# A change to a kernel

A Trainium2 kernel in raw Bass. Each change is traced through the code before it is run; then its result is given, and at the end why.

## The inputs

The reference program's inputs, by name, type and shape:

~~~text
x: float32 [8, 100, 128]
ctx_1024: float32 [8, 1444, 128]
ctxb_2048x8: float32 [8, 1444, 8]
mask_1x1xSxS2_bk0: bool [1, 1, 100, 1444]
g_xattn: float32 [2]
g_ffn: float32 [2]
L0_xattn_Wq: float32 [128, 128]
L0_xattn_bq: float32 [128]
L0_xattn_Wk: float32 [128, 128]
L0_xattn_bk: float32 [128]
L0_xattn_Wv: float32 [128, 128]
L0_xattn_bv: float32 [128]
L0_xattn_Wo: float32 [128, 128]
L0_xattn_bo: float32 [128]
L0_ffn_gate_weight: float32 [64, 128]
L0_ffn_e_bias: float32 [64]
L0_ffn_w1: float32 [64, 64, 128]
L0_ffn_w2: float32 [64, 128, 64]
L0_ffn_w3: float32 [64, 64, 128]
L0_ffn_shared_gate: float32 [128, 128]
L0_ffn_shared_up: float32 [128, 128]
L0_ffn_shared_down: float32 [128, 128]
L1_xattn_Wq: float32 [128, 128]
L1_xattn_bq: float32 [128]
L1_xattn_Wk: float32 [128, 128]
L1_xattn_bk: float32 [128]
L1_xattn_Wv: float32 [128, 128]
L1_xattn_bv: float32 [128]
L1_xattn_Wo: float32 [128, 128]
L1_xattn_bo: float32 [128]
L1_ffn_router_w: float32 [8, 128]
L1_ffn_gate_w: float32 [8, 352, 128]
L1_ffn_up_w: float32 [8, 352, 128]
L1_ffn_down_w: float32 [8, 128, 352]
~~~

## The kernel

This version passes the check below. Parts that the changes do not touch are left out, as marked.

~~~python
from contextlib import ExitStack
import concourse.bass as bass
from concourse import mybir
F32 = mybir.dt.float32
F32R = mybir.dt.float32r
BF16 = mybir.dt.bfloat16
U8 = mybir.dt.uint8
ALU = mybir.AluOpType
ACT = mybir.ActivationFunctionType
AX = mybir.AxisListType.X
B, S, D = 8, 100, 128
NK = 1444
KEY_TILE = 121
KEY_TILES = -(-NK // KEY_TILE)
LAST_ROWS = NK - (KEY_TILES - 1) * KEY_TILE
NKP = KEY_TILES * KEY_TILE
H, DH, G, J = 16, 8, 4, 4
HQ = H * S
GQ = J * S
# ... lines 20 to 22 left out
SCALE = float(DH) ** -0.5
BIG = 1e30
EPS = 1e-5
TOK = B * S
HALF = TOK // 2
HB = B // 2
# ... lines 29 to 38 left out
MAX_W = 482
MAX_STARTS = [0, MAX_W, NK - MAX_W]
MAX_PAIR, MAX_THIRD, MAX_CHUNK = range(3)
MAX_QUADS = [[q for j in range(J) for q in ((MAX_PAIR, j, 0), (MAX_PAIR, j, 2), (MAX_THIRD, j, 2))],
             [(MAX_CHUNK, j, c) for j in range(J) for c in range(3)]]
QUADS = len(MAX_QUADS[0])
QUADS_AHEAD = 2
ROW_SLOT = QUADS - QUADS_AHEAD
# ... lines 47 to 59 stand in the diff
            "xnT1a_0", "xnT1a_1", "logits0a", "xnT1b", "logits0b", "ranks", "wT0", "moe_sum0", "y0_0", "y0_1", "xnT2_0", "xnT2_1", "q1_0", "q1_1",
            "xnT3a_0", "xnT3a_1", "logits1a", "xnT3b", "logits1b", "wT1", "moe_sum1", "y1_0", "y1_1"]
ACT_STEPS = ["root0", "xnT0_0", "xnT0_1", "tanh", "energy_exp",
             "root1a", "xnT1a_0", "xnT1a_1", "router0a", "root1b", "xnT1b", "router0b", "wT0", "yT0",
             "root2", "xnT2_0", "xnT2_1",
             "root3a", "xnT3a_0", "xnT3a_1", "root3b", "xnT3b", "router1", "wT1", "yT1"]
PE_MARK = {name: i + 1 for i, name in enumerate(PE_STEPS)}
ACT_MARK = {name: i + 1 for i, name in enumerate(ACT_STEPS)}
def flamingo(nc, a, out, scratch):
    with ExitStack() as ctx:
        def sb(name, shape, dt=F32):
            return ctx.enter_context(nc.sbuf_tensor(name, shape, dt))
        def sem(name):
            return ctx.enter_context(nc.semaphore(name))
        ident = sb("ident", [128, 128])
# ... lines 75 to 80 stand in the diff
        ones_f = sb("ones_f", [128, 128])
        zero_b = sb("zero_b", [128, 512], BF16)
        tie_mask = sb("tie_mask", [100, 8, 8])
        gates = sb("gates", [128, 4])
        tgates = sb("tgates", [128, 4])
# ... lines 86 to 98 left out
        xnT = sb("xnT", [128, TOK])
        stats = sb("stats", [100, B, 6])
        mv = sb("mv", [100, B, 2])
        rstd = sb("rstd", [100, B])
        var = sb("var", [100, B])
# ... lines 104 to 112 stand in the diff
        egate = sb("egate", [KEY_TILE, B * KEY_TILES])
        ctxT = [sb(f"ctxT{i}", [128, NKP]) for i in range(2)]
        khi = [sb(f"khi{i}", [128, NK], F32R) for i in range(2)]
        klo = [sb(f"klo{i}", [128, NK], F32R) for i in range(2)]
        kst = [sb(f"kst{i}", [128, G, NK], F32R) for i in range(2)]
        vraw = [sb(f"vraw{i}", [KEY_TILE, V_PER, 128]) for i in range(2)]
        vaug = [sb(f"vaug{i}", [128, KEY_TILES, H * 9 + 24]) for i in range(2)]
        qsel = sb("qsel", [128, G, TOK], F32R)
        qhi = sb("qhi", [128, TOK], F32R)
        qlo = sb("qlo", [128, TOK], F32R)
        qst = [sb(f"qst{i}", [128, HQ], F32R) for i in range(2)]
        qbd = [sb(f"qbd{i}", [128, GQ], F32R) for i in range(2)]
        mx_part = sb("mx_part", [128, H * 3])
        rowmax = sb("rowmax", [100, 128])
        mrow = sb("mrow", [H, S], F32R)
        junk = sb("junk", [100, 2, 2, MAX_W], BF16)
        probs = [sb(f"probs{i}", [KEY_TILE, HQ]) for i in range(2)]
        oraw = sb("oraw", [128, GQ])
        rden = sb("rden", [100, H])
# ... lines 132 to 157 left out
        w_hi = [over(qst[k // 2], k % 2 * 768, [128, 3, 128], F32R) for k in range(RING)]
        w_lo = [over(qst[k // 2], k % 2 * 768 + 384, [128, 3, 128], F32R) for k in range(RING)]
# ... lines 160 to 170 left out
        ps = ctx.enter_context(nc.psum_tensor("ps", [128, 2, 512], F32))
        pm = ctx.enter_context(nc.psum_tensor("pm", [128, 4, 512], F32))
        po = ctx.enter_context(nc.psum_tensor("po", [128, 512], F32))
        pc = ctx.enter_context(nc.psum_tensor("pc", [128, 512], F32))
        first_k_bank = [pc[:], pm[:, 2, :], pm[:, 3, :]]
        first_v_bank = [pm[:, 0, :], pm[:, 1, :], po[:]]
        logits_of = {"a": pm[:, 0, :], "b": pm[:, 1, :]}
        logits_at = pm[:, 0, :]
        consts_early = sem("consts_early")
# ... lines 180 to 185 stand in the diff
        pe_done = sem("pe_done")
        pool_init = sem("pool_init")
        A = [dict((n, sem(f"{n}{l}")) for n in (
            "scores_ready", "probs_ready", "pv_done", "oraw_ready", "chunk_ready", "max_taken", "tail_ready",
            "khi_ready", "klo_ready", "vraw_ready", "v_written", "qstack_ready", "qbd_ready", "mrow_ready",
            "maxrow_ready", "kproj_done", "vproj_done", "onorm_ready", "onormT_ready", "tail_step", "rowmax_ready")) for l in range(2)]
        for l in range(2):
            for n in ("ctx_in", "kstack_in", "mrow_in"):
                A[l][n] = [sem(f"{n}{l}_{i}") for i in range(2)]
            A[l]["qsel_in"] = sem(f"qsel_in{l}")
        M = [dict((n, sem(f"m{n}{l}")) for n in (
            "gate_ready", "up_ready", "silu_done", "prod_done", "weighted", "h_high", "h_low", "w_high", "w_low",
            "down_done", "w_out")) for l in range(2)]
        for l in range(2):
            M[l]["w_in"] = [sem(f"w_in{l}_{i}") for i in range(RING)]
            M[l]["wb_in"] = [sem(f"wb_in{l}_{i}") for i in range(RING)]
        out_done = sem("out_done")
        block = ctx.enter_context(nc.Block())
        marks = {}
        @block.vector
        def _(dve):
            n = [0]
            def step(ins, name=None):
                n[0] += 1
                ins.then_inc(dve_done, 1)
                dve.wait_ge(dve_done, n[0])
                if name:
                    marks[name] = n[0]
            def several(instructions, name=None):
                for ins in instructions:
                    n[0] += 1
                    ins.then_inc(dve_done, 1)
                dve.wait_ge(dve_done, n[0])
                if name:
                    marks[name] = n[0]
            def layer_norm(p, part=""):
                b0, b1 = PARTS.get(part, (0, B))
                several(nc.vector.bn_stats(stats[:, b, :], xres[:, b, :]) for b in range(b0, b1))
                several(nc.vector.bn_aggr(mv[:, b, :], stats[:, b, :]) for b in range(b0, b1))
# ... lines 225 to 228 left out
                step(nc.vector.tensor_tensor(f, r, r, ALU.mult))
                step(nc.vector.tensor_tensor(f, f, v, ALU.mult))
                step(nc.vector.tensor_scalar(f, f, -0.5, 1.5, ALU.mult, ALU.add))
                step(nc.vector.tensor_tensor(r, r, f, ALU.mult))
                for lo in range(b0, b1, HB):
                    several((nc.vector.tensor_scalar(xn[:, b, :], xres[:, b, :], mv[:, b, 0:1], rstd[:, b:b + 1],
                                                     ALU.subtract, ALU.mult) for b in range(lo, min(lo + HB, b1))),
                            f"xn{p}{part}_{(lo - b0) // HB}")
            def first_k_low(l):
                for c, (lo, w) in enumerate(CHUNKS):
                    dve.wait_ge(A[l]["khi_ready"], c + 1)
                    nc.vector.scalar_tensor_tensor(klo[0][:, lo:lo + w], first_k_bank[c][:, 0:w], bk[l][:, 0:1],
                                                   khi[0][:, lo:lo + w], ALU.add, ALU.subtract)\
                        .then_inc(A[l]["klo_ready"], 1)
# ... lines 243 to 254 stand in the diff
                    cols = slice(v * HALF, (v + 1) * HALF)
                    keep = (any_b if l == 0 else ones_f)[:, 0:S].unsqueeze(1).broadcast_to([128, HB, S])
                    dve.wait_ge(pe_done, PE_MARK[f"q{l}_{v}"])
                    step(nc.vector.scalar_tensor_tensor(q_f32[v].rearrange("p (b q) -> p b q", q=S),
                                                        ps[:, v, 0:HALF].rearrange("p (b q) -> p b q", q=S),
                                                        bq[l][:, 0:1], keep, ALU.add, ALU.mult))
                    step(nc.vector.tensor_copy(qhi[:, cols], q_f32[v]), f"qhi{l}")
                several((nc.vector.tensor_tensor(qlo[:, v * HALF:(v + 1) * HALF], q_f32[v],
                                                 qhi[:, v * HALF:(v + 1) * HALF], ALU.subtract) for v in range(2)),
                        f"q_ready{l}")
            def energy_gates():
                dve.wait_ge(energy_in, 32 * B)
                en = tmpf[0:KEY_TILE, 0:B * KEY_TILES * 8].rearrange("p (t e) -> p t e", e=8)
                step(nc.vector.scalar_tensor_tensor(en, en, -1.0, en, ALU.mult, ALU.max))
                step(nc.vector.tensor_reduce(egate[:], en, AX, ALU.add))
                step(nc.vector.tensor_scalar(egate[:], egate[:], 10.0 / 8.0, -1.0, ALU.mult, ALU.add), "energy")
# ... lines 271 to 273 left out
            several([nc.vector.memset(ones_b[:], 1.0), nc.vector.memset(ones_f[:], 1.0), nc.vector.memset(zero_b[:], 0.0),
# ... lines 275 to 277 left out
            def attention(l):
                s = A[l]
                parts = mx_part[0:S, :].rearrange("q (g j c) -> q g j c", j=J, c=3)
                def k_low(b, c):
                    lo, w = CHUNKS[c]
                    dve.wait_ge(s["khi_ready"], b * 3 + (c + 1))
                    nc.vector.scalar_tensor_tensor(klo[b % 2][:, lo:lo + w], pc[:, 0:w], bk[l][:, 0:1],
                                                   khi[b % 2][:, lo:lo + w], ALU.add, ALU.subtract)\
                        .then_inc(s["klo_ready"], 1)
                def quad_max(b, k):
# ... lines 288 to 290 left out
                    for i in range(2):
# ... lines 292 to 295 left out
                        elif kind == MAX_PAIR:
                            mask = negq[:, 0:2 * MAX_W].rearrange("q (c n) -> q c n", n=MAX_W)
                            ins = nc.vector.tensor_tensor_reduce(junk[:, i], bank, mask, 1.0, -3e38, ALU.add, ALU.max,
                                                                 parts[:, x + i, j, 0:1])
                        else:
                            for g in (2 * i, 2 * i + 1):
                                ins = nc.vector.tensor_tensor_reduce(junk[:, i, g % 2, :], pm[0:S, g, 0:MAX_W],
                                                                     negq[:, NK - MAX_W:NK], 1.0, -3e38, ALU.add, ALU.max,
                                                                     parts[:, g, j, 1:2])
                        ins.then_inc(s["max_taken"], 1)
                def row_max(b):
# ... lines 307 to 309 left out
                    nc.vector.tensor_reduce(rowmax[:, 0:H], mx_part[0:S, :].rearrange("q (h c) -> q h c", c=3)[:, :, 0:(2, 3)[l]],
                                            AX, ALU.max).then_inc(s["rowmax_ready"], 1)
                def normalise(b):
                    turned = pc[0:S, :].rearrange("q (h e) -> q h e", e=32)
                    dve.wait_ge(s["tail_ready"], 3 * b + 1)
                    nc.vector.reciprocal(rden[:].unsqueeze(2), turned[:, :, DH:DH + 1]).then_inc(s["tail_step"], 1)
                    dve.wait_ge(s["tail_step"], b * TAIL + 1)
                    nc.vector.tensor_tensor(onorm[:].rearrange("q (h d) -> q h d", d=DH), turned[:, :, 0:DH],
                                            rden[:].unsqueeze(2).broadcast_to([S, H, DH]), ALU.mult)\
# ... lines 319 to 343 left out
                step(nc.vector.tensor_scalar(wo[l][:], wo[l][:], tgates[:, l:l + 1], None, ALU.mult))
                step(nc.vector.scalar_tensor_tensor(xres[:], bo[l][0:S, :].unsqueeze(1).broadcast_to([S, B, D]),
                                                    tgates[0:S, l:l + 1], xres[:], ALU.mult, ALU.add))
# ... lines 347 to 362 left out
                dve.wait_ge(s["qstack_ready"], G * B)
# ... lines 364 to 372 left out
            def weights_low(l, u, slot):
                dve.wait_ge(M[l]["w_high"], u + 1)
                nc.vector.tensor_tensor(w_lo[slot], wts[slot][:], w_hi[slot], ALU.subtract).then_inc(M[l]["w_low"], 1)
            def experts(l):
                m = M[l]
                def hidden_low(u, v):
                    dve.wait_ge(m["h_high"], u * 2 + (v + 1))
                    nc.vector.tensor_tensor(h_lo[v], hw[v], h_hi[v], ALU.subtract).then_inc(m["h_low"], 1)
                def prod(u, v):
# ... lines 382 to 385 left out
                    nc.vector.tensor_tensor(tu[v], pm[:, 2 + v, 0:HALF], sg[v], ALU.mult)\
# ... lines 387 to 404 left out
                for v in range(2):
                    dve.wait_ge(pe_done, PE_MARK[f"y{l}_{v}"])
                    xh = xres[:, v * HB:(v + 1) * HB, :]
                    step(nc.vector.scalar_tensor_tensor(
                        xh, ps[0:S, v, :].rearrange("p (b d) -> p b d", d=D), tgates[0:S, 2 + l:3 + l], xh,
                        ALU.mult, ALU.add), f"moe_out{l}_{v}")
            def split_tokens(l, part):
# ... lines 412 to 415 left out
                step(nc.vector.tensor_tensor(x_lo[:, cols], xnT[:, cols], x_hi[:, cols], ALU.subtract), f"tokens{l}{part}")
            def route0(part):
# ... lines 418 to 427 left out
                step(nc.vector.tensor_tensor(r3(t0), r3(sc), ebias[:].unsqueeze(1).broadcast_to([100, nb, E0]), ALU.add))
                several(nc.vector.max(top8[:, b0 * NG + j, :], t0[:, j * PER_G:(j + 1) * PER_G]) for j in range(nb * NG))
                step(nc.vector.tensor_tensor(gsc[:, groups], top8[:, groups, 0], top8[:, groups, 1], ALU.add))
                best_of(g3(gsc), g3(gsel), TOP_G, b0, nb)
                step(nc.vector.tensor_tensor(r4(t1), r4(t0), gsel[:, groups].unsqueeze(2)
                                             .broadcast_to([100, nb * NG, PER_G]), ALU.mult))
                several(nc.vector.max(top8[:, b0 * NG + b, :], r3(t1)[:, b, :]) for b in range(nb))
                several(nc.vector.match_replace(r3(t0)[:, b, :], top8[:, b0 * NG + b, :], r3(t1)[:, b, :], -BIG)
                        for b in range(nb))
                step(nc.vector.tensor_scalar(sel, t0, -BIG, None, ALU.is_equal))
                several([nc.vector.tensor_copy(rsel_b[:, b0:b1, :], r3(sel)),
                         nc.vector.tensor_tensor(w, sel, sc, ALU.mult)], f"chosen{part}")
            def weights0():
# ... lines 441 to 444 left out
                step(nc.vector.tensor_scalar(rsum[:], rsum[:], ROUTE_SCALE, None, ALU.mult))
                step(nc.vector.tensor_tensor(r3(rw), r3(rw), rsum[:].unsqueeze(2).broadcast_to([100, B, E0]), ALU.mult))
                dve.wait_ge(pe_done, PE_MARK["ranks"])
                step(nc.vector.tensor_scalar(rt[1], pc[0:S, :], CAP, None, ALU.is_lt))
                step(nc.vector.tensor_tensor(rw, rw, rt[1], ALU.mult), "weights0")
            def best_of(vals, sel, top, b0, nb):
                shape = [100, nb, 8, 8]
                t0, t1 = over(xn, b0 * D, shape), over(xn, b0 * D + nb * 64, shape)
                mine, other = vals.unsqueeze(3).broadcast_to(shape), vals.unsqueeze(2).broadcast_to(shape)
                several([nc.vector.tensor_tensor(t0, other, mine, ALU.is_gt),
                         nc.vector.tensor_tensor(t1, other, mine, ALU.is_equal)])
                step(nc.vector.tensor_tensor(t1, t1, tie_mask[:].unsqueeze(1).broadcast_to(shape), ALU.mult))
# ... lines 457 to 459 left out
            def route1():
# ... lines 461 to 464 left out
                step(nc.vector.tensor_tensor(r3(lg), logits_at[0:S, 0:B * E1].rearrange("p (b e) -> p b e", e=E1),
                                             rsum[:].unsqueeze(2).broadcast_to([100, B, E1]), ALU.subtract), "logits_sub")
# ... lines 467 to 469 left out
                step(nc.vector.tensor_tensor(r3(ex), r3(ex), rsum[:].unsqueeze(2).broadcast_to([100, B, E1]), ALU.mult))
                best_of(r3(ex), r3(sl), 2, 0, B)
                step(nc.vector.tensor_tensor(rw[:, 0:B * E1], ex, sl, ALU.mult), "weights1")
            dve.wait_ge(consts_early, len(CONSTS_EARLY) * 16)
            dve.wait_ge(pool_init, 2)
# ... lines 475 to 497 left out
            experts(1)
        @block.gpsimd
        def _(pool):
            nc.gpsimd.memset(maskT_u[:, KEY_TILES - 1, :], 0).then_inc(pool_init, 1)
            nc.gpsimd.memset(tmpf[:], 1.0).then_inc(pool_init, 1)
# ... lines 503 to 511 stand in the diff
                def max_queries(b):
                    if b >= 2:
                        pool.wait_ge(s["chunk_ready"], (b - 1) * 2 * QUADS)
                    nc.gpsimd.tensor_tensor(qbd[b % 2][:].rearrange("p (j q) -> p j q", q=S),
                                            qhi[:, b * S:(b + 1) * S].unsqueeze(1).broadcast_to([128, J, S]),
                                            head4_mask[:].unsqueeze(2).broadcast_to([128, J, S]),
                                            ALU.mult).then_inc(s["qbd_ready"], 1)
                def score_queries(b, par):
                    if not (isinstance(b, int) and b < 2):
                        pool.wait_ge(s["pv_done"], b * KEY_TILES - KEY_TILES)
                    for g in range(G):
                        nc.gpsimd.tensor_tensor(
                            qst[par][0:96, g * GQ:(g + 1) * GQ].rearrange("p (j q) -> p j q", q=S),
                            qsel[0:96, g, bass.ds(b * S, S)].unsqueeze(1).broadcast_to([96, J, S]),
                            head_mask[0:96, :].unsqueeze(2).broadcast_to([96, J, S]),
                            ALU.mult).then_inc(s["qstack_ready"], 1)
                def values(b, c, par):
# ... lines 529 to 533 left out
                    dst = vaug[par][0:KEY_TILE, c * V_PER:(c + 1) * V_PER, 0:H * 9].rearrange("p t (h e) -> p t h e", e=9)[:, :, :, 0:DH]
                    bias = bv[l][0:KEY_TILE, :].rearrange("p (h e) -> p h e", e=DH).unsqueeze(1)\
                        .broadcast_to([KEY_TILE, V_PER, H, DH])
                    nc.gpsimd.tensor_tensor(raw4 if l else dst, raw4, bias, ALU.add).then_inc(s["v_written"], 1)
                    if l == 1:
                        pool.wait_ge(s["v_written"], b * (3 * ops) + (c * ops + 1))
                        gate = egate[:, bass.ds(b * KEY_TILES + c * V_PER, V_PER)]
                        nc.gpsimd.tensor_tensor(dst, raw4, gate.unsqueeze(2).unsqueeze(3)
                                                .broadcast_to([KEY_TILE, V_PER, H, DH]), ALU.mult)\
                            .then_inc(s["v_written"], 1)
                def prep(b, par):
                    score_queries(b, par)
                    if b + 1 < B:
                        max_queries(b + 1)
                    for c in range(V_CHUNKS):
                        values(b, c, par)
                if l == 1:
# ... lines 551 to 557 stand in the diff
                max_queries(1)
                if l == 0:
                    pool.wait_ge(consts_late, len(CONSTS_LATE) * 16)
                else:
                    pool.wait_ge(dve_done, marks["gate_ready"])
                for c in range(V_CHUNKS):
                    values(0, c, 0)
                pool.wait_ge(s["qsel_in"], 3 * G * 16)
                score_queries(0, 0)
                if l == 0:
# ... lines 568 to 574 stand in the diff
                for i in range((B - 2) // 2):
                    for k in range(2):
                        prep(i * 2 + (2 + k), k)
            def experts(l):
                m = M[l]
                def weigh(u, slot):
                    pool.wait_ge(m["wb_in"][slot], landed(u, slot, RING, 16 * SPREADS[l]))
                    for v in range(2):
# ... lines 583 to 585 left out
                        nc.gpsimd.tensor_tensor(hw[v], tu[v], wb[slot][:, v * HALF:(v + 1) * HALF],
                                                ALU.mult).then_inc(m["weighted"], 1)
# ... lines 588 to 599 left out
        def _(act):
# ... lines 601 to 605 left out
            def root_all(p):
                act.wait_ge(dve_done, marks[f"var{p}"])
                step(nc.scalar.activation(rstd[:], var[:], ACT.Sqrt), f"root{p}")
            def transposed(p):
                for v in range(2):
                    act.wait_ge(pe_done, PE_MARK[f"xnT{p}_{v}"])
                    step(nc.scalar.copy(xnT[:, v * HALF:(v + 1) * HALF].rearrange("p (b q) -> p b q", q=S),
                                        ps[:, v, :].rearrange("p (b q) -> p b q", q=128)[:, :, 0:S]), f"xnT{p}_{v}")
            def part_turned(p, v):
                act.wait_ge(pe_done, PE_MARK[f"xnT{p}a_{v}"])
                b0, b1 = v * HB, min((v + 1) * HB, PARTS["a"][1])
                step(nc.scalar.copy(xnT[:, b0 * S:b1 * S].rearrange("p (b q) -> p b q", q=S),
                                    pm[:, v, 0:(b1 - b0) * 128].rearrange("p (b q) -> p b q", q=128)[:, :, 0:S]),
                     f"xnT{p}a_{v}")
            def root(p, part):
                b0, b1 = PARTS[part]
                act.wait_ge(dve_done, marks[f"var{p}{part}"])
                step(nc.scalar.activation(rstd[:, b0:b1], var[:, b0:b1], ACT.Sqrt), f"root{p}{part}")
            def rest_turned(p):
# ... lines 625 to 629 left out
                step(nc.scalar.copy(xnT[:, b0 * S:b1 * S].rearrange("p (b q) -> p b q", q=S),
                                    ps[:, 0, 0:(b1 - b0) * 128].rearrange("p (b q) -> p b q", q=128)[:, :, 0:S]),
                     f"xnT{p}b")
            def router0(part):
                b0, b1 = PARTS[part]
                act.wait_ge(pe_done, PE_MARK[f"logits0{part}"])
                step(nc.scalar.activation(rsc[:, b0 * E0:b1 * E0], logits_of[part][0:S, 0:(b1 - b0) * E0], ACT.Exp,
                                          scale=-1.0), f"router0{part}")
            def attention(l):
                s = A[l]
                def exp_group(b, t, g):
                    r, n = rows_of(t), (b * KEY_TILES + t) * G + g
# ... lines 642 to 644 left out
                    nc.scalar.activation(probs[t % 2][0:r, g * GQ:(g + 1) * GQ], ps[0:r, n % 2, 0:GQ], ACT.Exp,
                                         scale=SCALE).then_inc(s["probs_ready"], 1)
                def k_high(b, c):
# ... lines 648 to 652 left out
                    nc.scalar.activation(khi[b % 2][:, lo:lo + w], pc[:, 0:w], ACT.Identity, bias=bk[l][:, 0:1])\
                        .then_inc(s["khi_ready"], 1)
                def max_row(b):
# ... lines 656 to 658 left out
                    nc.scalar.activation(mrow[:], pc[0:H, 0:S], ACT.Identity, scale=-1.0).then_inc(s["mrow_ready"], 1)
                def v_raw(b, c):
                    act.wait_ge(s["vproj_done"], b * 3 + (c + 1))
                    act.wait_ge(s["v_written"], (b * 3 + c - 1) * (1, 2)[l])
                    nc.scalar.copy(vraw[(c + b) % 2][:].rearrange("p t n -> p (t n)"), pc[0:KEY_TILE, :])\
                        .then_inc(s["vraw_ready"], 1)
                def outputs(b):
# ... lines 666 to 668 left out
                    nc.scalar.copy(oraw[:], po[:, 0:GQ]).then_inc(s["oraw_ready"], 1)
# ... lines 670 to 695 left out
                if l == 0:
                    act.wait_ge(dve_done, marks["energy"])
                    step(nc.scalar.activation(egate[:], egate[:], ACT.Exp, scale=-1.0), "energy_exp")
# ... lines 699 to 701 left out
            def weights_high(l, u, slot):
# ... lines 703 to 706 left out
                nc.scalar.copy(w_hi[slot], wts[slot][:]).then_inc(m["w_high"], 1)
            def silu(l, u, v):
# ... lines 709 to 712 left out
                nc.scalar.activation(sg[v], ps[:, v, 0:HALF], ACT.Silu).then_inc(m["silu_done"], 1)
            def experts(l):
                m = M[l]
                def hidden_high(u, v):
# ... lines 717 to 719 left out
                    nc.scalar.copy(h_hi[v], hw[v]).then_inc(m["h_high"], 1)
# ... lines 721 to 739 left out
                step(nc.scalar.copy(yT.rearrange("p (v n) -> p v n", v=2), pm[:, 0:2, 0:HALF]), f"yT{l}")
            def first_k(l):
                for c, (lo, w) in enumerate(CHUNKS):
                    act.wait_ge(A[l]["kproj_done"], c + 1)
                    nc.scalar.activation(khi[0][:, lo:lo + w], first_k_bank[c][:, 0:w], ACT.Identity, bias=bk[l][:, 0:1])\
                        .then_inc(A[l]["khi_ready"], 1)
            def first_v(l):
                s = A[l]
                for c in range(V_CHUNKS):
                    act.wait_ge(s["vproj_done"], c + 1)
                    if c == 2:
                        act.wait_ge(s["v_written"], (1, 2)[l])
                    nc.scalar.copy(vraw[c % 2][:].rearrange("p t n -> p (t n)"), first_v_bank[c][0:KEY_TILE, :])\
                        .then_inc(s["vraw_ready"], 1)
            root_all(0)
# ... lines 755 to 760 stand in the diff
            attention(0)
            rest_turned(1)
            router0("b")
            silu(0, 0, 0)
            silu(0, 0, 1)
            act.wait_ge(pe_done, PE_MARK["wT0"])
            step(nc.scalar.copy(wT.rearrange("p (v b q) -> p v b q", v=2, q=S),
# ... lines 768 to 775 left out
            act.wait_ge(dve_done, marks["logits_sub"])
# ... lines 777 to 780 left out
            step(nc.scalar.copy(wT[0:E1, :].rearrange("p (v b q) -> p v b q", v=2, q=S),
# ... lines 782 to 784 left out
        def _(pe):
# ... lines 786 to 790 left out
            def transpose_tokens(p):
                for v in range(2):
                    pe.wait_ge(dve_done, marks[f"xn{p}_{v}"])
                    for b in range(HB):
                        mm = nc.tensor.transpose(ps[:, v, b * 128:b * 128 + S], xn[:, v * HB + b, :], ident[0:S, 0:S])
                    step(mm, f"xnT{p}_{v}")
            def queries(l):
                for v in range(2):
                    pe.wait_ge(act_done, ACT_MARK[f"xnT{2 * l}_{v}"])
                    step(nc.tensor.matmul(ps[:, v, 0:HALF], wq[l][:], xnT[:, v * HALF:(v + 1) * HALF],
# ... lines 801 to 807 left out
            def first_v(l):
                s = A[l]
                for c in range(V_CHUNKS):
                    for i in range(V_PER):
                        t = c * V_PER + i
                        mm = nc.tensor.matmul(first_v_bank[c][0:KEY_TILE, i * 128:(i + 1) * 128],
                                              ctxT[0][:, t * KEY_TILE:(t + 1) * KEY_TILE], wv[l][:],
                                              start=True, stop=True)
                    mm.then_inc(s["vproj_done"], 1)
            def turn(p, part):
                b0, b1 = PARTS[part]
                for lo in range(b0, b1, HB):
                    v = (lo - b0) // HB
                    pe.wait_ge(dve_done, marks[f"xn{p}{part}_{v}"])
                    for b in range(lo, min(lo + HB, b1)):
                        dst = pm[:, v, :] if part == "a" else ps[:, 0, :]
                        mm = nc.tensor.transpose(dst[:, (b - lo) * 128:(b - lo) * 128 + S], xn[:, b, :], ident[0:S, 0:S])
                    step(mm, f"xnT{p}{part}" + (f"_{v}" if part == "a" else ""))
            def logits(l, part):
# ... lines 827 to 829 left out
                for b in range(b0, b1):
                    dst, i = (logits_of[part], b - b0) if l == 0 else (logits_at, b)
                    mm = nc.tensor.matmul(dst[0:S, i * e:(i + 1) * e], xnT[:, b * S:(b + 1) * S], w[:],
                                          start=True, stop=True)
                step(mm, f"logits{l}{part}")
            def attention(l):
# ... lines 836 to 848 left out
                def v_chunk(b, c):
# ... lines 850 to 855 left out
                    for i in range(V_PER):
                        t = c * V_PER + i
                        mm = nc.tensor.matmul(pc[0:KEY_TILE, i * 128:(i + 1) * 128],
                                              ctxT[b % 2][:, t * KEY_TILE:(t + 1) * KEY_TILE], wv[l][:],
                                              start=True, stop=True)
                    mm.then_inc(s["vproj_done"], 1)
                def max_quad(b, k):
# ... lines 863 to 869 left out
                    for i, bank in enumerate((0, 2, 1, 3) if kind == MAX_PAIR else (0, 1, 2, 3)):
                        g, c = (x + bank // 2, bank % 2) if kind == MAX_PAIR else (bank, x)
                        lo, rows = MAX_STARTS[c], slice(32 * g, 32 * g + 32)
# ... lines 873 to 876 left out
                        mm = nc.tensor.matmul(pm[0:S, bank, 0:MAX_W], qbd[b % 2][rows, j * S:(j + 1) * S],
                                              khi[b % 2][rows, lo:lo + MAX_W], start=True, stop=True,
                                              tile_position=(32 * g, 0))
                        if bank % 2 == 1:
                            mm.then_inc(s["chunk_ready"], 1)
                def max_rows(b):
                    pe.wait_ge(s["rowmax_ready"], b + 1)
                    if b >= 1:
                        pe.wait_ge(s["vraw_ready"], b * 3 + 3)
                    else:
                        pe.wait_ge(s["klo_ready"], 6)
                    nc.tensor.transpose(pc[:, 0:S], rowmax[:], ident[0:S, 0:S]).then_inc(s["maxrow_ready"], 1)
                def scores(b, t, g):
# ... lines 890 to 908 stand in the diff
                    pe.wait_ge(s["probs_ready"], (b * KEY_TILES + t) * G + G)
                    if t == 0:
                        pe.wait_ge(s["v_written"], (b * 3 + 3) * (1, 2)[l])
                        if b >= 1:
                            pe.wait_ge(s["oraw_ready"], b)
                    for g in range(G):
                        for j in range(J):
                            h = J * g + j
                            mm = nc.tensor.matmul(po[32 * j:32 * j + 32, g * S:(g + 1) * S],
# ... lines 918 to 920 left out
                                                  tile_position=(0, 32 * j), skip_group_check=True)
                    mm.then_inc(s["pv_done"], 1)
                def turn_out(b):
# ... lines 924 to 928 left out
                    for g in range(G):
                        mm = nc.tensor.transpose(pc[0:S, g * 128:(g + 1) * 128], oraw[:, g * S:(g + 1) * S], ident[:])
                    mm.then_inc(s["tail_ready"], 1)
                def turn_back(b):
                    pe.wait_ge(s["onorm_ready"], b + 1)
                    nc.tensor.transpose(pc[:, 0:S], onorm[:], ident[0:S, 0:S]).then_inc(s["tail_ready"], 1)
# ... lines 935 to 987 left out
            def experts(l, opening=False):
                m = M[l]
                units = (UNITS0, UNITS1)[l]
                def product(dst, hi, lo, x_high, x_low, alone):
                    for k, (w, x) in enumerate(((hi, x_high), (lo, x_high), (hi, x_low))):
                        mm = nc.tensor.matmul(dst, w, x, start=(alone and k == 0), stop=(alone and k == 2),
                                              skip_group_check=not alone)
                    return mm
                def gate_up(u, slot):
                    pe.wait_ge(m["w_low"], u + 1)
                    for v in range(2):
# ... lines 999 to 1001 left out
                        product(ps[:, v, 0:HALF], w_hi[slot][:, 0, :], w_lo[slot][:, 0, :], x_hi[:, cols], x_lo[:, cols],
# ... lines 1003 to 1010 left out
                if opening:
                    pe.wait_ge(dve_done, marks[f"tokens{l}b"])
# ... lines 1013 to 1015 left out
                for v in range(2):
                    nc.tensor.matmul(pm[:, v, 0:HALF], zero_b[:, 0:128], zero_b[:, 0:HALF], start=True, stop=False,
                                     skip_group_check=True)
# ... lines 1019 to 1026 left out
                for v in range(2):
                    mm = nc.tensor.matmul(pm[:, v, 0:HALF], zero_b[:, 0:128], zero_b[:, 0:HALF], start=False, stop=True,
                                          skip_group_check=True)
                step(mm, f"moe_sum{l}")
                pe.wait_ge(act_done, ACT_MARK[f"yT{l}"])
                for v in range(2):
                    for b in range(HB):
                        mm = nc.tensor.transpose(ps[0:S, v, b * D:(b + 1) * D], yT[:, (v * HB + b) * S:(v * HB + b + 1) * S],
                                                 ident[:])
                    step(mm, f"y{l}_{v}")
            def weights_across(l, e):
                pe.wait_ge(dve_done, marks[f"weights{l}"])
                w3 = rw[:, 0:B * e].rearrange("p (b e) -> p b e", e=e)
                for b in range(B):
                    mm = nc.tensor.transpose(pm[0:e, b // HB, (b % HB) * 128:(b % HB) * 128 + S], w3[:, b, :],
                                             ident[0:S, 0:S])
                step(mm, f"wT{l}")
            pe.wait_ge(consts_early, len(CONSTS_EARLY) * 16)
            pe.wait_ge(pool_init, 3)
            first_k(0)
            transpose_tokens(0)
            pe.wait_ge(dve_done, marks["any_diag"])
            pe.wait_ge(A[0]["klo_ready"], 3)
            step(nc.tensor.matmul(pc[:, 0:S], ones_f[0:S, :], any_diag[:], start=True, stop=True), "any_b")
# ... lines 1051 to 1057 stand in the diff
            logits(0, "b")
            experts(0, opening=True)
            pe.wait_ge(dve_done, marks["chosenb"])
            for b in range(B):
                for c in range(b + 1):
                    mm = nc.tensor.matmul(pc[0:S, b * E0:(b + 1) * E0], (before_b[:] if c == b else ones_b[0:S, 0:S]),
                                          rsel_b[:, c, :], start=(c == 0), stop=(c == b))
            step(mm, "ranks")
# ... lines 1066 to 1078 left out
        def _(sp):
            sp.dma_start(xres[:], a["x"].rearrange("b q d -> q b d")).then_inc(x_in, 16)
            def context(l, b, par):
                s = A[l]
                if not (isinstance(b, int) and b < 2):
                    sp.wait_ge(s["vproj_done"], b * 3 - 3)
                sp.dma_start(ctxT[par][:, 0:NK], a["ctxT"][bass.ds(b, 1)].rearrange("a p n -> p (a n)"))\
                    .then_inc(s["ctx_in"][par], 16)
            def stack(l, b, par):
                s = A[l]
                sp.wait_ge(s["klo_ready"], b * 3 + 3)
                if not (isinstance(b, int) and b < 2):
                    sp.wait_ge(s["pv_done"], b * KEY_TILES - KEY_TILES)
                for g in range(G):
                    for i, part in enumerate((khi, klo, khi)):
                        sp.dma_start(kst[par][32 * i:32 * i + 32, g, :].bitcast(F32),
# ... lines 1095 to 1103 stand in the diff
                                    ("bo", bo)):
                    tile_of[f"{name}{l}"] = tiles[l]
            context(0, 0, 0)
# ... lines 1107 to 1112 stand in the diff
                .then_inc(mask_in, 16)
            sp.dma_start(maskT_u[0:LAST_ROWS, KEY_TILES - 1, :], a["maskT"][full:NK]).then_inc(mask_in, 16)
            for name in CONSTS_LATE:
                sp.dma_start(tile_of[name][:], a[name]).then_inc(consts_late, 16)
            sp.wait_ge(pool_init, 2)
            context(0, 1, 1)
            def energies():
                en = tmpf[0:KEY_TILE, 0:B * KEY_TILES * 8].rearrange("p (b t e) -> p b t e", b=B, e=8)
                for b in range(B):
                    sp.dma_start(en[:, b, 0:KEY_TILES - 1, :],
# ... lines 1123 to 1128 stand in the diff
                    for g in range(G):
                        sp.dma_start(qsel[32 * part:32 * part + 32, g, :].bitcast(F32),
# ... lines 1131 to 1136 stand in the diff
                context(l, 3, 1)
                row(l, 1)
                for b in range(2, B):
                    stack(l, b, b % 2)
                    if b + 2 < B:
                        context(l, b + 2, b % 2)
                    row(l, b)
            def experts(l):
                m = M[l]
                units = (UNITS0, UNITS1)[l]
                def weights(u, slot):
                    if not (isinstance(u, int) and u < RING):
                        sp.wait_ge(m["w_low"], u - (RING - 1))
                    sp.dma_start(wts[slot][:], a[f"experts{l}"][bass.ds(u, 1)].rearrange("a p c n -> p (a c) n"))\
                        .then_inc(m["w_in"][slot], 16)
                def spread(u, slot):
                    if not (isinstance(u, int) and u < RING):
                        sp.wait_ge(m["weighted"], u * 2 - (2 * RING - 2))
                    if l == 0:
                        for i in range(2):
                            sp.dma_start(wb[slot][64 * i:64 * i + 64, :],
                                         scratch[0][bass.ds(u * 2 + i, 1), :].broadcast_to([64, TOK]))\
                                .then_inc(m["wb_in"][slot], 16)
                    else:
                        sp.dma_start(wb[slot][:], scratch[1][bass.ds(u * 16, 16), :].unsqueeze(1)
                                     .broadcast_to([16, 8, TOK])).then_inc(m["wb_in"][slot], 16)
                for u in range(RING):
                    weights(u, u)
                sp.wait_ge(act_done, ACT_MARK[f"wT{l}"])
                if l == 0:
                    sp.dma_start(scratch[0][0:E0, :], wT).then_inc(m["w_out"], 16)
                    sp.dma_start(scratch[0][E0:E0 + 2, :].rearrange("a (b n) -> a b n", n=100),
                                 ones_f[0:2, 0:100].unsqueeze(1).broadcast_to([2, 8, 100])).then_inc(m["w_out"], 16)
                    sp.wait_ge(m["w_out"], 32)
                else:
                    per = UNITS1 * STRETCHES[1] // E1
                    sp.dma_start(scratch[1].rearrange("(e s) t -> e s t", s=per),
                                 wT[0:E1, :].unsqueeze(1).broadcast_to([E1, per, TOK])).then_inc(m["w_out"], 16)
                    sp.wait_ge(m["w_out"], 16)
# ... lines 1176 to 1191 left out
            sp.wait_ge(dve_done, marks["moe_out1_1"])
            sp.dma_start(out.rearrange("b q d -> q b d"), xres[:]).then_inc(out_done, 16)
            sp.wait_ge(out_done, 16)
_IN = ["x", "ctxT", "ctxb", "mask", "maskT", "experts0", "experts1"] + CONSTS_EARLY + CONSTS_LATE
def kernel(**inputs):
# ... lines 1197 to 1199 left out
    i = {k: np.asarray(v) for k, v in inputs.items()}
    a = {"x": i["x"], "ctxT": i["ctx_1024"].transpose(0, 2, 1), "ctxb": i["ctxb_2048x8"]}
    mask = i["mask_1x1xSxS2_bk0"][0, 0]
    a["mask"], a["maskT"] = mask, mask.T
    f = np.float32
# ... lines 1205 to 1210 stand in the diff
    a["gates"] = np.broadcast_to(np.concatenate([i["g_xattn"], i["g_ffn"]]), (128, 4))
    for l in range(2):
        w = {n: i[f"L{l}_xattn_W{n}"] for n in "qkvo"}
        if l == 0:
            w = {n: m.T for n, m in w.items()}
# ... lines 1216 to 1219 left out
        a[f"bv{l}"], a[f"bo{l}"] = np.broadcast_to(b["v"], (128, 128)), np.broadcast_to(b["o"], (128, 128))
    a["wr0"], a["wr1"] = i["L0_ffn_gate_weight"].T, i["L1_ffn_router_w"].T
    a["ebias"] = np.broadcast_to(i["L0_ffn_e_bias"], (S, E0))
# ... lines 1223 to 1245 left out
~~~

## The check

Each version is built for the chip and then run in the instruction-level simulator with its race detector on. The run must end, and the outputs must be finite and agree with the reference within bounds. A version can fail by a data race, a semaphore race, a deadlock, NaN or inf, wrong values, a read of memory that it has not written, or a refusal by the build. The simulator fills memory that was never written with NaN and refuses most reads of bytes that still belong to an earlier tile.

## Change 1, to the kernel above

~~~diff
--- before.py
+++ after.py
@@ -47,13 +47,14 @@
 TURN_OUT_SLOT, TURN_BACK_SLOT, OUT_SLOT, K_SLOT, V_SLOT = 1, 2, 3, 4, 7
 FIRST_K_AFTER, FIRST_K_TAKEN = [1, 3, 5], [2, 4, 6]
 TAIL, OUT_TAKEN = 2, 2
+MASK_ROWS = 31
 PARTS = {"a": (0, 6), "b": (6, 8)}
 TURN_SLOT, LOGITS_SLOT = 4, 6
 def rows_of(t):
     return KEY_TILE if t < KEY_TILES - 1 else LAST_ROWS
 def landed(n, slot, ring, each):
     return n * (each // ring) + (each - slot * (each // ring))
-CONSTS_EARLY = ["wk0", "bk0", "wv0", "ident", "wq0", "bq0", "head4_mask"]
+CONSTS_EARLY = ["wk0", "bk0", "wv0", "ident", "wq0", "bq0", "head4_mask", "first"]
 CONSTS_LATE = ["head_mask", "bv0", "gates", "wo0", "bo0", "before", "tie_mask", "wr0", "ebias",
                "wk1", "bk1", "wv1", "wq1", "bq1", "bv1", "wo1", "bo1", "wr1"]
 PE_STEPS = ["xnT0_0", "xnT0_1", "any_b", "q0_0", "q0_1",
@@ -75,6 +76,7 @@
         ident_b = sb("ident_b", [128, 128], BF16)
         head_mask = sb("head_mask", [128, J])
         head4_mask = sb("head4_mask", [128, J])
+        first = sb("first", [128, S])
         before = sb("before", [100, S])
         before_b = sb("before_b", [100, S], BF16)
         ones_b = sb("ones_b", [128, 128], BF16)
@@ -104,9 +106,11 @@
         fix = sb("fix", [100, B])
         mask_u = sb("mask_u", [100, NK], U8)
         maskT_u = sb("maskT_u", [KEY_TILE, KEY_TILES, S], U8)
+        mask_s = sb("mask_s", [128, NK], U8)
+        any_s = sb("any_s", [128, 2])
+        any_two = sb("any_two", [100, 2])
         negq = sb("negq", [100, NK], BF16)
         any_q = sb("any_q", [100, 1])
-        any_big = sb("any_big", [100, 1])
         any_diag = sb("any_diag", [100, S])
         any_b = sb("any_b", [128, S])
         negT = sb("negT", [KEY_TILE, KEY_TILES, S], BF16)
@@ -180,6 +184,12 @@
         consts_late = sem("consts_late")
         x_in = sem("x_in")
         mask_in = sem("mask_in")
+        rows_in = sem("rows_in")
+        any_in = sem("any_in")
+        rows_ready = sem("rows_ready")
+        ones_ready = sem("ones_ready")
+        rows_spread = sem("rows_spread")
+        first_ready = sem("first_ready")
         energy_in = sem("energy_in")
         dve_done = sem("dve_done")
         act_done = sem("act_done")
@@ -243,12 +253,13 @@
             def mask_rows():
                 dve.wait_ge(mask_in, 48)
                 step(nc.vector.tensor_reduce(any_q[:], mask_u[:], AX, ALU.max))
-                several([nc.vector.tensor_scalar(any_big[:], any_q[:], BIG, None, ALU.mult),
+                several([nc.vector.tensor_scalar(any_two[:, 0:1], any_q[:], BIG, None, ALU.mult),
+                         nc.vector.tensor_scalar(any_two[:, 1:2], any_q[:], -BIG, None, ALU.mult),
                          nc.vector.tensor_scalar(any_diag[:], ident[0:S, 0:S], any_q[:, 0:1], None, ALU.mult)], "any_diag")
                 dve.wait_ge(pe_done, PE_MARK["any_b"])
                 step(nc.vector.tensor_copy(any_b[:], pc[:, 0:S]), "any_b")
             def mask_fill():
-                several([nc.vector.tensor_scalar(negq[:], mask_u[:], 1.0, any_big[:, 0:1], ALU.subtract, ALU.mult),
+                several([nc.vector.tensor_scalar(negq[:], mask_u[:], 1.0, any_two[:, 0:1], ALU.subtract, ALU.mult),
                          nc.vector.tensor_copy(ident_b[:], ident[:])])
             def queries(l):
                 for v in range(2):
@@ -503,9 +514,7 @@
             for i in range(2):
                 nc.gpsimd.memset(ctxT[i][:, NK:NKP], 0.0).then_inc(pool_init, 1)
                 nc.gpsimd.memset(vaug[i][:], 1.0).then_inc(pool_init, 1)
-                pool.wait_ge(pool_init, 3 * i + 4)
-                nc.gpsimd.memset(kst[i][96:128, :, :].bitcast(F32), 1.0).then_inc(pool_init, 1)
-                pool.wait_ge(pool_init, 3 * i + 5)
+            pool.wait_ge(pool_init, 6)
             def attention(l):
                 s = A[l]
                 ops = (1, 2)[l]
@@ -551,7 +560,7 @@
                     pool.wait_ge(pe_done, PE_MARK["y0_1"])
                     for i in range(2):
                         nc.gpsimd.memset(vaug[i][:], 1.0).then_inc(pool_init, 1)
-                    pool.wait_ge(pool_init, 12)
+                    pool.wait_ge(pool_init, 10)
                 pool.wait_ge(consts_early, len(CONSTS_EARLY) * 16)
                 pool.wait_ge(dve_done, marks[f"qhi{l}"])
                 max_queries(0)
@@ -568,7 +577,7 @@
                     pool.wait_ge(mask_in, 48)
                     pool.wait_ge(dve_done, marks["any_b"])
                     nc.gpsimd.tensor_scalar(negT[:], maskT_u[:], 1.0, BIG, ALU.subtract, ALU.mult).then_inc(pool_init, 1)
-                    pool.wait_ge(pool_init, 9)
+                    pool.wait_ge(pool_init, 7)
                     nc.gpsimd.tensor_tensor(negT[:], negT[:], any_b[0:KEY_TILE, :].unsqueeze(1)
                                             .broadcast_to([KEY_TILE, KEY_TILES, S]), ALU.mult).then_inc(pool_init, 1)
                 prep(1, 1)
@@ -755,6 +764,16 @@
             act.wait_ge(consts_early, len(CONSTS_EARLY) * 16)
             first_k(0)
             transposed(0)
+            act.wait_ge(rows_in, 32)
+            act.wait_ge(any_in, 32)
+            nc.scalar.activation(kst[0][96:128, 0, :], mask_s[96:128, :], ACT.Identity, scale=any_s[96:128, 0:1],
+                                 bias=any_s[96:128, 1:2]).then_inc(rows_ready, 1)
+            act.wait_ge(rows_ready, 1)
+            nc.scalar.activation(kst[0][96:97, 0, :], mask_s[96:97, :], ACT.Identity, scale=0.0,
+                                 bias=ones_f[96:97, 0:1]).then_inc(ones_ready, 1)
+            for i in range(2):
+                nc.scalar.copy(qst[i][96:128, :].rearrange("p (h q) -> p h q", q=S),
+                               first[96:128, :].unsqueeze(1).broadcast_to([32, H, S])).then_inc(first_ready, 1)
             act.wait_ge(consts_late, len(CONSTS_LATE) * 16)
             step(nc.scalar.activation(tgates[:], gates[:], ACT.Tanh), "tanh")
             first_v(0)
@@ -890,19 +909,23 @@
                     r, n = rows_of(t), (b * KEY_TILES + t) * G + g
                     if t == 0 and g == 0:
                         if l == 0 and b == 0:
-                            pe.wait_ge(pool_init, 10)
+                            pe.wait_ge(pool_init, 8)
+                            pe.wait_ge(rows_spread, 7 * 16)
+                            pe.wait_ge(first_ready, 2)
                         pe.wait_ge(s["kstack_in"][b % 2], landed(b, b % 2, 2, 192))
                         pe.wait_ge(s["qstack_ready"], b * 4 + 4)
                         pe.wait_ge(s["mrow_in"][b % 2], landed(b, b % 2, 2, 16))
                     if n >= 2:
                         pe.wait_ge(s["probs_ready"], n - 1)
-                    mm = nc.tensor.matmul(ps[0:r, n % 2, 0:GQ], kst[b % 2][0:97, g, t * KEY_TILE:t * KEY_TILE + r],
-                                          qst[b % 2][0:97, g * GQ:(g + 1) * GQ], start=True, stop=(l == 1))
+                    rows = (128, 97)[l]
+                    mm = nc.tensor.matmul(ps[0:r, n % 2, 0:GQ], kst[b % 2][0:rows, g, t * KEY_TILE:t * KEY_TILE + r],
+                                          qst[b % 2][0:rows, g * GQ:(g + 1) * GQ], start=True, stop=(l == 1),
+                                          skip_group_check=(l == 0))
                     if l == 0:
-                        mm = nc.tensor.matmul(ps[0:r, n % 2, 0:GQ].rearrange("p (j q) -> p j q", q=S),
+                        mm = nc.tensor.matmul(ps[0:r, n % 2, 0:GQ].rearrange("p (j q) -> p j q", q=S)[:, :, MASK_ROWS:S],
                                               ident_b[0:r, 0:r],
-                                              negT[0:r, t, :].unsqueeze(1).broadcast_to([r, J, S]),
-                                              start=False, stop=True)
+                                              negT[0:r, t, MASK_ROWS:S].unsqueeze(1).broadcast_to([r, J, S - MASK_ROWS]),
+                                              start=False, stop=True, skip_group_check=True)
                     mm.then_inc(s["scores_ready"], 1)
                 def weigh(b, t):
                     r = rows_of(t)
@@ -1051,7 +1074,7 @@
             queries(0)
             first_v(0)
             pe.wait_ge(dve_done, marks["any_b"])
-            pe.wait_ge(pool_init, 8)
+            pe.wait_ge(pool_init, 6)
             pe.wait_ge(consts_late, len(CONSTS_LATE) * 16)
             attention(0)
             turn(1, "b")
@@ -1095,9 +1118,11 @@
                                      part[b % 2][32 * g:32 * g + 32, :].bitcast(F32)).then_inc(s["kstack_in"][par], 16)
             def row(l, b):
                 sp.wait_ge(A[l]["mrow_ready"], b + 1)
+                if l == 0 and b == 0:
+                    sp.wait_ge(first_ready, 2)
                 sp.dma_start(qst[b % 2][96:97, :].bitcast(F32),
                              mrow[:].bitcast(F32)).then_inc(A[l]["mrow_in"][b % 2], 16)
-            tile_of = dict(ident=ident, head_mask=head_mask, head4_mask=head4_mask,
+            tile_of = dict(ident=ident, head_mask=head_mask, head4_mask=head4_mask, first=first,
                            before=before, tie_mask=tie_mask, gates=gates, wr0=wr0, wr1=wr1, ebias=ebias)
             for l in range(2):
                 for name, tiles in (("wq", wq), ("wk", wk), ("wv", wv), ("wo", wo), ("bq", bq), ("bk", bk), ("bv", bv),
@@ -1107,6 +1132,8 @@
             for name in CONSTS_EARLY:
                 sp.dma_start(tile_of[name][:], a[name]).then_inc(consts_early, 16)
             sp.dma_start(mask_u[:], a["mask"]).then_inc(mask_in, 16)
+            sp.dma_start(mask_s[97:128, :], a["mask"][0:MASK_ROWS]).then_inc(rows_in, 16)
+            sp.dma_start(mask_s[96:97, :], a["mask"][0:1]).then_inc(rows_in, 16)
             sp.wait_ge(pool_init, 1)
             full = (KEY_TILES - 1) * KEY_TILE
             sp.dma_start(maskT_u[:, 0:KEY_TILES - 1, :], a["maskT"][0:full].rearrange("(t p) q -> p t q", p=KEY_TILE))\
@@ -1123,6 +1150,10 @@
                                  a["ctxb"][b, 0:full].rearrange("(t p) e -> p t e", p=KEY_TILE)).then_inc(energy_in, 16)
                     sp.dma_start(en[0:LAST_ROWS, b, KEY_TILES - 1, :], a["ctxb"][b, full:NK]).then_inc(energy_in, 16)
             def attention(l):
+                if l == 0:
+                    sp.wait_ge(dve_done, marks["any_diag"])
+                    sp.dma_start(any_s[97:128, :], any_two[0:MASK_ROWS, :]).then_inc(any_in, 16)
+                    sp.dma_start(any_s[96:97, :], any_two[0:1, :]).then_inc(any_in, 16)
                 stack(l, 0, 0)
                 for part, tile, mark in ((0, qhi, "qhi"), (1, qhi, "qhi"), (2, qlo, "q_ready")):
                     sp.wait_ge(dve_done, marks[f"{mark}{l}"])
@@ -1131,6 +1162,12 @@
                                      tile[32 * g:32 * g + 32, :].bitcast(F32)).then_inc(A[l]["qsel_in"], 16)
                 if l == 0:
                     energies()
+                    sp.wait_ge(ones_ready, 1)
+                    for i in range(2):
+                        for g in range(G):
+                            if (i, g) != (0, 0):
+                                sp.dma_start(kst[i][96:128, g, :].bitcast(F32), kst[0][96:128, 0, :].bitcast(F32))\
+                                    .then_inc(rows_spread, 16)
                 context(l, 2, 0)
                 stack(l, 1, 1)
                 row(l, 0)
@@ -1205,6 +1242,7 @@
     row = np.arange(128)
     a["ident"] = np.eye(128, dtype=f)
     a["head_mask"] = ((row[:, None] % 32 // DH == np.arange(J)) & (row[:, None] < 96)).astype(f)
+    a["first"] = (row[:, None] - 97 == row[:S]).astype(f)
     a["head4_mask"] = (row[:, None] % 32 // DH == np.arange(J)).astype(f)
     a["before"] = (row[:S, None] < row[:S]).astype(f)
     a["tie_mask"] = np.ascontiguousarray(np.broadcast_to((np.arange(8) < np.arange(8)[:, None]).astype(f), (S, 8, 8)))
~~~

### Trace

1. Hunks in order.
   - Constants: `MASK_ROWS = 31`; `"first"` joins `CONSTS_EARLY`, so its wait becomes 8*16 = 128.
   - SBUF: `first [128,100]`, `mask_s [128,1444]` U8, `any_s [128,2]`, `any_two [100,2]`; `any_big` goes.
   - Six semaphores: `rows_in`, `any_in`, `rows_ready`, `ones_ready`, `rows_spread`, `first_ready`.
   - Vector: `any_two` columns hold +BIG·any and -BIG·any; `negq` uses column 0.
   - Pool: the `kst[i][96:128]` memsets and their waits go; thresholds are renumbered 6, 7, 8, 10.
   - Scalar: writes `kst[0][96:128, 0, :]`, rewrites row 96, writes `qst[i][96:128, :]`.
   - PE: contraction over 128 rows for l=0 and 97 for l=1; the mask product covers queries 31..99 only.
   - SP: loads `mask_s` and `any_s`, spreads `kst` rows, and has a new wait in `row`.
   - Host: `a["first"]`.

2. `pool_init` is counted by hand. `maskT_u` gives 1 and `tmpf` 2; i=0 gives 3 and 4, i=1 gives 5 and 6. Then `pool.wait_ge(pool_init, 6)`. The `negT` `tensor_scalar` gives 7, waited as 7 before `negT` is re-read; the product gives 8, matching PE's `pool_init, 8`. In layer 1 two `vaug` memsets give 10, matching `pool_init, 10`. PE's earlier waits of 3 (`ctxT[0]` tail) and 6 agree too. Does a removed wait expose a memset pair? The six memsets touch six distinct regions and none reads another, so Q7 cores drifting between them hurt nothing. The count closes.

3. The removed ones must come from elsewhere. Row 96 of `kst` was 1 in every group of both buffers. Now `nc.scalar.activation(kst[0][96:97, 0, :], mask_s[96:97, :], ACT.Identity, scale=0.0, bias=ones_f[96:97, 0:1])` writes 0·mask+1 = 1 after `act.wait_ge(rows_ready, 1)`. That wait orders it behind the 32-row write over the same bytes. `mask_s[96:97]` comes from the second `rows_in` DMA, so its input is defined. `ones_f` is set by a Vector memset in a `several`, before `mask_rows`, which reads `ident` and so runs after the later `consts_early` wait. The chain `any_diag` → SP wait → `any_in` → Scalar therefore covers it.

4. Values in rows 97..127: `mask_s[97+i] = mask[i]`, i = 0..30, and `any_s[97+i] = any_two[i]`. The activation gives any·BIG·mask − BIG·any. For mask 1 the two terms have equal magnitude and cancel to 0; for mask 0 it is −1e30·any. If any is 0 the row is 0. That is the same quantity as `(maskT-1)*BIG*any_b`. `first[97+i, q]` is 1 only for q = i; row 96 has 96−97 = −1, hence all 0. Thus queries 0..30 receive one mask term and queries 31..99 receive 0·finite = 0. No inf arises, since 1e30 is finite in float32. An unmasked query below 31 adds exact 0 to its score.

5. PE products. `rows = (128, 97)[l]`; the first matmul writes columns 0..399 of bank n%2 with `start=True`. The second writes columns j*100+31 .. j*100+99 for j = 0..3, 4·69 = 276 columns, `start=False`. The Trainium skill's PSUM page says a write without `first_mm` adds where the bit is set; the first matmul set all 400 bits, so the sum is right and columns 0..30 keep the first product. Does a half-covered group trip the group check? Both carry `skip_group_check` in layer 0 and the last has `stop=True`. The moving slice has bf16 element alignment (offset 62 bytes + t*200), and its shape [r,4,69] equals the output's.

6. Does any of the 128 rows remain unwritten? `kst`: rows 0..95 by `stack`; rows 96..127 by Scalar for (0,0), and by `if (i, g) != (0, 0)` for the other 2·4−1 = 7 slabs. PE waits `rows_spread, 7 * 16` = 112, all seven increments, so no partial DMA count can satisfy it. Slab (0,0) follows transitively: SP waited `ones_ready, 1` before the first spread. `qst` rows 97..127: both buffers written by the Scalar copies, PE waits `first_ready, 2`. These waits occur only at l=0,b=0; b=1 follows in PE order. At b=2, `score_queries` rewrites 0..95 and `row` rewrites 96, so 97..127 survive. At b=7 the same holds for `qst[1]`.

7. Is the row-96 write in `qst` ordered? Scalar writes 96..127 including row 96 zeros; the `mrow` DMA overwrites row 96. `if l == 0 and b == 0: sp.wait_ge(first_ready, 2)` covers both buffers, and row(0,1) comes later on SP. Pool writes only 0:96, so those writers are disjoint.

8. Overlays. `w_hi` and `w_lo` lie over `qst`; they are written by experts after the scores, and the widened read belongs to the same matmuls that the previous code already had to finish first. In layer 1 only 97 rows are read: row 96 comes from `row`, rows 0..95 from Pool, so expert weights left in 97..127 do no harm. `kst` row 96 must still be 1 in layer 1; the former memset also ran only once, so nothing in between overwrites it. Where `q_f32` lives stands in lines left out (132 to 157); if it shared `qst`, the early `first` copies would meet it. No printed line places it there.

9. Could the new Scalar waits close a cycle? Scalar stops at `any_in, 32` after `transposed(0)`. It needs SP past `any_diag`. SP before that waits only for `pool_init` 1 and 2, met by Pool unconditionally. `any_diag` needs `mask_in, 48`, all issued by SP earlier. PE runs `any_b` after `any_diag` and before `queries(0)`, so Vector's `mask_rows` comes ahead of its `queries(0)`, which would wait on q0. What Vector needs earlier, `root0` and `khi_ready` 3, Scalar gave before the stop. SP then stacks on `klo_ready` 3, produced from `first_k`. SP's `ones_ready` wait follows `energies()`, so Scalar's later `energy` wait is fed. `context(l, 2, 0)` and `stack(l, 1, 1)` come after Scalar has resumed. No cycle is seen.

10. Sources of the small DMAs. `any_two` is read by SP after `marks["any_diag"]`, the count taken after all three instructions of that `several`; both columns have landed. `any_in` sums two DMAs and is waited at its total 32; `rows_in` likewise. `consts_early` at 128 covers `first` before the Scalar copies, and `tile_of` names it.

11. Legality. Scalar operands all start at partition 96: input U8, outputs float32r, `scale` and `bias` as [32,1] pointers. The ScalarE page allows per-partition pointer operands for both. DMA endpoints starting at partitions 96 and 97 keep partitions in dim 0. The spread DMAs read slab (0,0) and write other slabs, so source and destination do not overlap. Space grows by 400+1444+8+8−4 = 1856 bytes per partition before padding; the total cannot be formed with lines left out.

12. Weighing: counts, values, initial writes and ordering all close. The riskiest new access is PE's read of `kst` rows 97..127, closed by `pe.wait_ge(rows_spread, 7 * 16)` behind `sp.wait_ge(ones_ready, 1)`. What remains open is the unseen overlay list and the space total; neither shows a fault. The forecast is a pass.

Verdict before the run: it passes the check (chance of passing: 80 in 100).

### Result

The version passed the check. It also gave the right result on a Trainium2 chip.

## Why change 1 passed

A near version failed with a data race:

~~~text
RaceCondition: Serialization hazard (Pool instruction with Q7 core 6 reading SBUF partitions 96-111 then Pool instruction with Q7 core 0 reading SBUF partitions 96-111): the earlier instruction is Pool instruction #13 and engine Pool is only synchronized with Pool instructions through #10 when the current instruction issues; two Q7 cores both reading, or both writing, the same 16 SBUF partitions at the same time can corrupt data and hang the Pool engine (seen on trn2 hardware). Make the Pool engine wait for the earlier instruction's completion before it issues the current one.
Earlier instruction:
[cut]
~~~

From that version to this one:

~~~diff
--- before.py
+++ after.py
@@ -567,10 +567,4 @@
                 max_queries(1)
                 if l == 0:
-                    for i in range(2):
-                        nc.gpsimd.tensor_copy(qst[i][96:128, :].rearrange("p (h q) -> p h q", q=S),
-                                              first[96:128, :].unsqueeze(1).broadcast_to([32, H, S])).then_inc(first_ready, 1)
-                    pool.wait_ge(rows_ready, 1)
-                    nc.gpsimd.memset(kst[0][96:97, 0, :].bitcast(F32), 1.0).then_inc(ones_ready, 1)
-                if l == 0:
                     pool.wait_ge(consts_late, len(CONSTS_LATE) * 16)
                 else:
@@ -775,4 +769,10 @@
             nc.scalar.activation(kst[0][96:128, 0, :], mask_s[96:128, :], ACT.Identity, scale=any_s[96:128, 0:1],
                                  bias=any_s[96:128, 1:2]).then_inc(rows_ready, 1)
+            act.wait_ge(rows_ready, 1)
+            nc.scalar.activation(kst[0][96:97, 0, :], mask_s[96:97, :], ACT.Identity, scale=0.0,
+                                 bias=ones_f[96:97, 0:1]).then_inc(ones_ready, 1)
+            for i in range(2):
+                nc.scalar.copy(qst[i][96:128, :].rearrange("p (h q) -> p h q", q=S),
+                               first[96:128, :].unsqueeze(1).broadcast_to([32, H, S])).then_inc(first_ready, 1)
             act.wait_ge(consts_late, len(CONSTS_LATE) * 16)
             step(nc.scalar.activation(tgates[:], gates[:], ACT.Tanh), "tanh")
@@ -1119,4 +1119,6 @@
             def row(l, b):
                 sp.wait_ge(A[l]["mrow_ready"], b + 1)
+                if l == 0 and b == 0:
+                    sp.wait_ge(first_ready, 2)
                 sp.dma_start(qst[b % 2][96:97, :].bitcast(F32),
                              mrow[:].bitcast(F32)).then_inc(A[l]["mrow_in"][b % 2], 16)
~~~

The change could most easily have broken in filling partitions 96 to 127, work that in `kst` Pool used to do. Settled rule: a Pool instruction's Q7 cores are counted from its operand's start partition, so an operand at 96 gives partitions 96-111 to core 0, while one at 0 gives them to core 6. The message adds that two cores reading, or both writing, the same 16 partitions need a wait between.

The near version ran `nc.gpsimd.tensor_copy(qst[i][96:128, :]...` reading `first[96:128, :]`, right after `max_queries(1)`, which reads `qhi` from partition 0, with no wait between. A memset reads nothing, so these copies are the only Pool reads that start at 96 among the lines the repair removed, and the `max_queries` calls are the only Pool reads before them. The message's core 6 then core 0 on 96-111 is therefore a `max_queries` call and then a copy; the cut text does not say which of each. Different tensors do not help, since the clash is over partitions.

Here those copies are on Scalar: `nc.scalar.copy(qst[i][96:128, :]...`. Every Pool compute operand whose start is printed now starts at partition 0 (`qst[par][0:96, ...]` included), so each core keeps its own partitions. In the kernel before the change, the `kst[i][96:128, :, :]` memsets did start at 96, guarded by `pool.wait_ge(pool_init, 3 * i + 4)` and `3 * i + 5`. Those waits could go because the memsets went too. The new `first_ready` and `ones_ready` waits order the Scalar writes against SP's DMAs and PE's reads.

The trace in hindsight. No step decided the Pool risk that the near version shows; steps 3, 6 and 7 close the ordering of the rows moved to Scalar.

Step 2 is false in its reason: "six distinct regions ... so Q7 cores drifting between them hurt nothing". Distinct regions are not enough; the six are safe because all start at partition 0. Step 11's "`scale` and `bias` as [32,1] pointers" holds only for the first activation; the second has `scale=0.0` and a [1,1] bias. Its "input U8" is false for the two copies, which read `first`, an F32 tile, and take no pointer operands.

Recounted and correct: 8 and 10 for `pool_init`, 112 for `rows_spread`, 276 columns, 1856 bytes. Step 8's `q_f32` place and step 11's space total rested on left-out lines; the pass settles both for this build. Step 8 also argued row 96 from the earlier kernel.

To carry over. When Pool work on a partition slice is added, or Pool waits are removed, compare the start partitions of Pool operands with no wait between them: if different Q7 cores both read, or both write, the same 16 partitions, a wait or an explicit drain is needed even between different tensors.
